# A change to a kernel

A Trainium2 kernel in Tile. Each change is traced through the code before it is run; then its result is given, and at the end why.

## The inputs

The reference program's inputs, by name, type and shape:

~~~text
L0_attn_a_x: float32 [4, 512, 128]
L0_attn_a_q_w: float32 [16, 64, 128]
L0_attn_a_q_b: float32 [16, 1, 64]
L0_attn_a_k_w: float32 [16, 64, 128]
L0_attn_a_k_b: float32 [16, 1, 64]
L0_attn_a_v_w: float32 [16, 64, 128]
L0_attn_a_v_b: float32 [16, 1, 64]
L0_attn_a_l_w: float32 [128, 1024]
L0_attn_a_l_b: float32 [1, 128]
L0_attn_b_w_attn: float32 [384, 128]
L0_attn_b_w_proj: float32 [128, 128]
L0_ffn_Wr: float32 [128, 16]
L0_ffn_Wg: float32 [16, 128, 64]
L0_ffn_Wu: float32 [16, 128, 64]
L0_ffn_Wd: float32 [16, 64, 128]
L0_ffn_Sg: float32 [128, 128]
L0_ffn_Su: float32 [128, 128]
L0_ffn_Sd: float32 [128, 128]
L1_attn_a_slope_rate: float32 [8, 1, 1]
L1_attn_a_qkvu_w: float32 [512, 128]
L1_attn_a_qkvu_b: float32 [512]
L1_attn_a_out_w: float32 [128, 128]
L1_attn_a_out_b: float32 [128]
L1_attn_a_theta: float32 [8, 1, 16]
L1_attn_b_w_norm_in: float32 [128]
L1_attn_b_w_norm_out: float32 [128]
L1_attn_b_router_w1: float32 [128, 64]
L1_attn_b_router_w2: float32 [64, 3]
L1_attn_b_router_b2: float32 [3]
L1_attn_b_ttt_w1: float32 [128, 32]
L1_attn_b_ttt_b1: float32 [32]
L1_attn_b_ttt_w2: float32 [32, 32]
L1_attn_b_ttt_b2: float32 [32]
L1_attn_b_lambdas: float32 [8]
L1_attn_b_slr_wq1: float32 [128, 32]
L1_attn_b_slr_wq2: float32 [128, 32]
L1_attn_b_slr_wk1: float32 [128, 32]
L1_attn_b_slr_wk2: float32 [128, 32]
L1_attn_b_slr_wv: float32 [128, 32]
L1_attn_b_slr_wo: float32 [32, 128]
L1_attn_b_slr_lam: float32 []
L1_attn_b_landmarks: float32 [64, 128]
L1_attn_b_mix_w: float32 [256, 128]
L1_attn_b_bus_compress: float32 [128, 128]
L1_attn_b_bus_expand: float32 [128, 128]
L1_attn_b_bus_publish: float32 [128, 128]
L1_ffn_W1: float32 [512, 128]
L1_ffn_b1: float32 [512]
L1_ffn_W2: float32 [128, 512]
L1_ffn_b2: float32 [128]
L2_attn_a_Wq: float32 [128, 128]
L2_attn_a_bq: float32 [128]
L2_attn_a_Wk: float32 [128, 128]
L2_attn_a_bk: float32 [128]
L2_attn_a_Wv: float32 [128, 128]
L2_attn_a_bv: float32 [128]
L2_attn_a_Wo: float32 [128, 128]
L2_attn_a_bo: float32 [128]
L2_attn_a_beta: float32 [1]
L2_attn_b_in_proj_w: float32 [512, 128]
L2_attn_b_conv_w: float32 [256, 4]
L2_attn_b_conv_b: float32 [256]
L2_attn_b_x_proj_w: float32 [96, 256]
L2_attn_b_dt_proj_w: float32 [256, 64]
L2_attn_b_dt_proj_b: float32 [256]
L2_attn_b_A_log: float32 [256, 16]
L2_attn_b_D: float32 [256]
L2_attn_b_out_proj_w: float32 [128, 256]
L2_ffn_gate_w: float32 [8, 128]
L2_ffn_gate_b: float32 [8]
L2_ffn_w1: float32 [8, 128, 176]
L2_ffn_b1: float32 [8, 176]
L2_ffn_w3: float32 [8, 128, 176]
L2_ffn_b3: float32 [8, 176]
L2_ffn_w2: float32 [8, 176, 128]
L2_ffn_b2: float32 [8, 128]
L2_ffn_sw1: float32 [128, 176]
L2_ffn_sb1: float32 [176]
L2_ffn_sw3: float32 [128, 176]
L2_ffn_sb3: float32 [176]
L2_ffn_sw2: float32 [176, 128]
L2_ffn_sb2: float32 [128]
L3_attn_a_qkv_w: float32 [128, 384]
L3_attn_a_qkv_b: float32 [384]
L3_attn_a_out_w: float32 [128, 128]
L3_attn_a_out_b: float32 [128]
L3_attn_b_in_proj_w: float32 [128, 512]
L3_attn_b_conv_w: float32 [256, 1, 4]
L3_attn_b_conv_b: float32 [256]
L3_attn_b_x_proj_w: float32 [256, 96]
L3_attn_b_dt_proj_w: float32 [64, 256]
L3_attn_b_dt_proj_b: float32 [256]
L3_attn_b_A_log: float32 [256, 16]
L3_attn_b_D_param: float32 [256]
L3_attn_b_out_proj_w: float32 [256, 128]
L3_ffn_wf: float32 [128, 128]
L3_ffn_uf: float32 [128, 128]
L3_ffn_bf: float32 [128]
L3_ffn_wi: float32 [128, 128]
L3_ffn_ui: float32 [128, 128]
L3_ffn_bi: float32 [128]
L3_ffn_wc: float32 [128, 128]
L3_ffn_uc: float32 [128, 128]
L3_ffn_bc: float32 [128]
L3_ffn_wo: float32 [128, 128]
L3_ffn_uo: float32 [128, 128]
L3_ffn_bo: float32 [128]
L3_ffn_in_c: float32 [128]
~~~

## The kernel

This version passes the check below. Parts that the changes do not touch are left out, as marked.

~~~python
from contextlib import ExitStack
import numpy as np
import concourse.bacc as bacc
import concourse.bass as bass
import concourse.tile as tile
from concourse import mybir
from concourse.bass_utils import run_bass_kernel_spmd
from concourse.masks import make_identity
F32 = mybir.dt.float32
AF = mybir.ActivationFunctionType
ALU = mybir.AluOpType
AX = mybir.AxisListType
# ... lines 13 to 22 left out
LATE = ("L2a", "L2f", "L2b", "L3a", "L3f", "L3b")
# ... lines 24 to 26 left out
        self.at = {}
# ... lines 28 to 35 left out
        self.at[name] = (group, off, a.shape)
# ... lines 37 to 64 left out
def pack(i):
# ... lines 66 to 71 left out
    pk.add("const", "aug_q", (p % 32 == 8).astype(np.float32)[:, None])
# ... lines 73 to 91 left out
    for n, at in (("q", 0), ("k", 128)):
# ... lines 93 to 99 left out
    for n, at in (("q", 0), ("k", 128)):
# ... lines 101 to 203 left out
    def at(self, n, f, *a):
        self.todo.setdefault(n, []).append((f, a))
# ... lines 206 to 208 left out
class Net:
    def __init__(self, ctx, tc, pk, dram):
# ... lines 211 to 242 left out
        for n, v in (("1e-5", 1e-5), ("1e-6", 1e-6), ("f32", 1.1920929e-07)):
            self.eps[n] = cp.tile([P, 1], F32, name="eps" + n.replace("-", "_"))
# ... lines 245 to 255 left out
    def load_late(self):
        if "L2a" not in self.w:
            late = self.ctx.enter_context(self.tc.tile_pool(name="late", bufs=1))
            self.load(late, *LATE)
            self.load_rows(late, "late")
    def W(self, name):
        g, off, (r, c) = self.pk.at[name]
        return self.w[g][:r, off : off + c]
# ... lines 264 to 274 left out
    def rsqrt(self, out, in_, eps, scale=1.0):
        self.nc.scalar.activation(out, in_, AF.Sqrt, bias=self.eps[eps], scale=scale)
        self.nc.vector.reciprocal(out, out)
    def transposed(self, pp, tag, outT, tok, pin=False):
        ps = pp.tile([P, CB, P], F32, tag=tag, name="ps_tr")
# ... lines 280 to 284 left out
    def moments(self, b, keep=lambda i: i):
# ... lines 286 to 290 left out
    def normed(self, b0, b1, keep=lambda i: i):
# ... lines 292 to 294 left out
    def roots(self, b0, b1, keep=lambda i: i):
# ... lines 296 to 301 left out
    def centred(self, b, keep=lambda i: i):
# ... lines 303 to 338 left out
    def add_to_x(self, b, ps, keep=lambda i: i):
# ... lines 340 to 342 left out
    def top2(self, sp, p, probs, n):
# ... lines 344 to 348 left out
        for _ in range(2):
# ... lines 350 to 373 left out
    def L0a(self):
        nc, tc = self.nc, self.tc
        LAG = 6
# ... lines 377 to 380 left out
        ):
            xT, rest = self.norm(pp)
            rest()
# ... lines 384 to 393 left out
            def key(m):
# ... lines 395 to 398 left out
                nc.scalar.activation(k[m], ps, AF.Identity, bias=kb[:, pr : pr + 1])
# ... lines 400 to 437 left out
            def sums(n):
# ... lines 439 to 450 left out
                if j == CB - 1:
                    ct[m] = rp.tile([P, S], F32, tag="ct", name="ct", bufs=13)
                    nc.vector.tensor_copy(ct[m], pc[m])
                    if m % 8 == 7:
                        for i in range(CB):
                            plan.at(n + LAG + 1 + 4 * i, output, m // 8, i)
# ... lines 457 to 483 left out
            for n in range(0, 32 * B + LAG + 16, 2):
# ... lines 485 to 487 left out
                if 0 <= n - LAG < 32 * B:
                    sums(n - LAG)
                    sums(n - LAG + 1)
                plan.run(n)
                plan.run(n + 1)
    def experts(
        self, pools, NH, last, weighed, n, wide, gates, hidden, w2, rest, bias=False
    ):
        nc, tc = self.nc, self.tc
        sp, rp, pp, dp = pools
        LAG = 12
# ... lines 499 to 506 left out
        plan = Plan()
        def turn(b):
            bs = slice(b * S, b * S + S)
            self.transposed(pp, "u", cwT[:, bs], cw[:, CB * b : CB * b + CB], pin=True)
            nc.sync.dma_start(dram[:, bs], cwT[off : off + n, bs])
# ... lines 512 to 540 left out
                        hc[b][:r, m, j * P : j * P + P],
                        w2[:r, m * D : m * D + D],
                        start=m == 0,
                        stop=m == NH - 1,
                        pin=True,
                    )
            if k == 1:
                self.add_to_x(b, po[b])
        groups = (weighed + 3) // 4
        for b in range(B):
            for k in range(groups):
                at = max(NH * b + min(4 * k + 4, weighed), LAG + 2 * k)
                plan.at(at - 3, fetch, b, k)
                plan.at(at, weigh, b, k)
            at = max(at, NH * b + NH - 1) + 2
            plan.at(at, output, b, 0)
            plan.at(at + 1, output, b, 1)
        for b in range(B):
            at = max(NH * b - 9, 2)
            if b > 0:
                plan.at(at, gates, b, cw[:, CB * b : CB * b + CB, off : off + n])
            plan.at(at + 6 if b > 0 else 6, turn, b)
        plan.at(1, rest)
        for at, f, *a in self.extra:
            plan.at(at, f, *a)
        self.extra = ()
        gates(0, cw[:, :CB, off : off + n])
        for m in range(NH * B + 4):
            if m < NH * B:
                b, k = divmod(m, NH)
                if k == 0:
                    hc[b] = rp.tile([P, NH, S], F32, name="hc", bufs=2)
                    if bias:
                        nc.gpsimd.memset(hc[b][32:64, NH - 1], 0.0)
                hidden(b, k, hc[b])
            plan.run(m)
    def L0f(self):
        nc, tc = self.nc, self.tc
        with (
            tc.tile_pool(name="l0f_s", bufs=1) as sp,
            tc.tile_pool(name="l0f_r", bufs=3) as rp,
            tc.tile_pool(name="l0f_p", bufs=4, space=PSUM) as pp,
            tc.tile_pool(name="l0f_d", bufs=1, space=DRAM) as dp,
        ):
            xT, rest = self.norm(pp)
            wg, wu, wd = self.W("f0_Wg"), self.W("f0_Wu"), self.W("f0_Wd")
            def gates(b, cw):
                pl = pp.tile([P, CB, 16], F32, tag="u", name="ps_l")
                for j in range(CB):
                    c = b * S + j * P
                    self.mm(pl[:, j], xT[:, c : c + P], self.W("f0_wr"), pin=True)
                pr = self.softmax_tok(rp, pl, 16)
                t2 = self.top2(rp, pr, pr, 16)
                nc.vector.tensor_copy(cw, t2)
            def hidden(b, m, hc):
                xb, cs = xT[:, b * S : b * S + S], slice(m * P, m * P + P)
                pg = pp.tile([P, S], F32, tag="mm", name="ps_g")
                self.mm(pg, wg[:, cs], xb, pin=True)
                pu = pp.tile([P, S], F32, tag="u", name="ps_u")
                self.mm(pu, wu[:, cs], xb, pin=True)
                sg = rp.tile([P, S], F32, name="sg")
                nc.scalar.activation(sg, pg, AF.Silu)
                nc.vector.tensor_tensor(hc[:, m], sg, pu, ALU.mult)
            self.experts((sp, rp, pp, dp), 9, P, 8, 16, 64, gates, hidden, wd, rest)
    def L0b(self):
        nc, tc = self.nc, self.tc
        SC = 8.0**-0.5
        NK, DROP = 448, S - 391
        BIG = 3.0e38
        with ExitStack() as es:
            sp = es.enter_context(tc.tile_pool(name="l0b_s", bufs=1))
            pp = es.enter_context(tc.tile_pool(name="l0b_p", bufs=7, space=PSUM))
            xT, rest = self.norm(pp)
            rp = es.enter_context(tc.tile_pool(name="l0b_r", bufs=3))
            q = [sp.tile([P, NT], F32, name=f"q{g}") for g in range(4)]
            k = [sp.tile([P, NT], F32, name=f"k{g}") for g in range(4)]
            def bank(name, shape=(P, S)):
                return pp.tile(list(shape), F32, tag="mm", name=name)
            def keep(i):
                tc.keep_in_program_order(i)
# ... lines 621 to 628 stand in the diff
                self.mm(ps, self.W("b0_kw")[:, g * P : g * P + P], xT[:, bs], pin=True)
                keep(nc.vector.tensor_scalar(k[g][:, bs], ps, self.W("aug_k"), None, ALU.add))
            tri = sp.tile([P, S], F32, name="tri")
            nc.gpsimd.memset(tri, 0.0)
            nc.gpsimd.affine_select(
                out=tri[:, S - P :],
                in_=tri[:, S - P :],
                compare_op=ALU.is_ge,
                fill=NEG,
                base=0,
                pattern=[[-1, P]],
                channel_multiplier=1,
            )
            zb = [sp.tile([P, 4, 63], F32, name=f"zb{n}") for n in range(4)]
            for t in zb:
                nc.gpsimd.memset(t, 0.0)
            vt = [
                self.xn.rearrange("p (j q) (h r) -> p j (q h) r", j=CB, r=32),
                sp.tile([P, CB, 16, 32], F32, name="v1"),
            ]
            def clear(t):
                nc.gpsimd.memset(t, 0.0)
                nc.gpsimd.memset(t[:, :, :, 8:9], 1.0)
            clear(vt[1])
            nmt = [sp.tile([P, CB, 4, 32], F32, name=f"nm{n}") for n in range(2)]
            for t in nmt:
                nc.gpsimd.memset(t, 0.0)
            steps = [(b, g, j) for b in range(B) for g in range(4) for j in (3, 2, 1, 0)]
            imp, ez = {}, {}
            def weights(n):
                b, g, j = steps[n]
                w = (j + 1) * P
                sc = [bank("ps_s") for _ in range(4)]
                for i in range(4):
                    r = slice(32 * i, 32 * i + 32)
                    self.mm(
                        sc[i][:, :w],
                        q[g][r, b * S + j * P : b * S + j * P + P],
                        k[g][r, b * S : b * S + w],
                        pin=True,
                    )
                z = rp.tile([P, 4], F32, tag="z", name="z")
                mx = rp.tile([P, 4], F32, tag="mx", name="mx")
                e = rp.tile([P, 4, S], F32, tag="e", name="e", bufs=5)
                for i in range(4):
                    red = nc.vector.tensor_tensor_reduce(
                        e[:, i, :w],
                        sc[i][:, :w],
                        tri[:, S - w :],
                        -1.0,
                        BIG,
                        ALU.add,
                        ALU.min,
                        mx[:, i : i + 1],
                    )
                    keep(red)
                    nc.scalar.activation(
                        e[:, i, :w],
                        e[:, i, :w],
                        AF.Exp,
                        bias=mx[:, i : i + 1],
                        scale=-1.0,
                        accum_out=z[:, i : i + 1],
                    )
                ez[n] = e, z
            def invert(n):
                keep(nc.vector.reciprocal(zb[n % 4][:, :, 31], ez[n][1]))
            def importance(n):
                b, g, j = steps[n]
                half, w, c = b // 2, (j + 1) * P, 4 * b + g
                if n % 32 == 0:
                    imp[half] = pp.tile([P, S], F32, tag="o", name="imp", bufs=1)
                e, zt = ez.pop(n)[0], zb[n % 4]
                for i in range(4):
                    self.mm(
                        imp[half][32 * i : 32 * i + 32, :w],
                        zt[:, i, 31 - c : 63 - c],
                        e[:, i, :w],
                        start=n % 32 == 0,
                        stop=n % 32 == 31,
                        pin=True,
                    )
            def choose(half):
                neg = sp.tile([P, 456], F32, name="neg")
                mask = sp.tile([P, S], F32, name="mask")
                nc.gpsimd.memset(neg[:, NK:], BIG)
                nc.gpsimd.memset(neg[:, NK + 7 :], NEG)
                nc.gpsimd.memset(mask[:, NK:], 0.0)
                keep(
                    nc.vector.tensor_scalar(
                        neg[:, NK - 1 :: -1], imp[half][:, :NK], -1.0 / S, None, ALU.mult
                    )
                )
                for _ in range((DROP + 7) // 8):
                    yield
                    m8 = rp.tile([P, 8], F32, tag="m8", name="m8")
                    keep(nc.vector.max(out=m8, in_=neg))
                    keep(
                        nc.vector.match_replace(
                            out=neg, in_to_replace=m8, in_values=neg, imm_value=-BIG
                        )
                    )
                nc.vector.tensor_scalar(
                    mask[:, :NK], neg[:, NK - 1 :: -1], -2.0e38, NEG, ALU.is_lt, ALU.mult
                )
                for b in (2 * half, 2 * half + 1):
                    for g in range(4):
                        nc.sync.dma_start(
                            k[g][8:P:32, b * S : b * S + S], mask[4 * b + g : P : 32, :]
                        )
            def largest(n, i):
                b, g, j = split(n)
                sc = bank("ps_s")
                r = slice(32 * i, 32 * i + 32)
                self.mm(
                    sc,
                    q[g][r, b * S + j * P : b * S + j * P + P],
                    k[g][r, b * S : b * S + S],
                    pin=True,
                )
                nm = nmt[n // 4 % 2]
                keep(
                    nc.vector.tensor_reduce(
                        nm[:, j, i, 9:10], sc, AX.X, ALU.max, negate=True
                    )
# ... lines 754 to 791 stand in the diff
                pt = bank("ps_t", (P, CB, P))
                for j in range(CB):
                    self.tr(pt[:, j], nm[:, j].rearrange("p i r -> p (i r)"))
                qb = q[g][:, b * S : b * S + S]
# ... lines 796 to 801 stand in the diff
                    c = b * S + j * P
                    self.mm(pv[:, j], xT[:, c : c + P], self.W("b0_vw"), pin=True)
                nc.scalar.copy(
                    vt[b % 2].rearrange("p j h d -> p (j h) d")[:, :, 0:8],
                    pv.rearrange("p j h d -> p (j h) d"),
                )
            es_, po, o, ots, oTs = {}, {}, {}, {}, {}
            def weigh(n, i):
                b, g, j = split(n)
                kc = b * S + j * P
                sc = bank("ps_st")
                r = slice(32 * i, 32 * i + 32)
                self.mm(sc, k[g][r, kc : kc + P], q[g][r, b * S : b * S + S], pin=True)
                if n not in es_:
                    es_[n] = rp.tile([P, 4, S], F32, tag="e", name="e", bufs=5)
                keep(nc.scalar.activation(es_[n][:, i], sc, AF.Exp))
            def gather(n):
                b, g, j = split(n)
                if j == 0:
                    po[g] = pp.tile([P, S], F32, tag="o", name="ps_o", bufs=1)
                for i in range(4):
                    self.mm(
                        po[g][32 * i : 32 * i + 32, :],
                        vt[b % 2][:, j, 4 * g + i],
                        es_[n][:, i],
                        start=j == 0,
                        stop=j == CB - 1,
                        pin=True,
                    )
                if j == CB - 1:
                    ot = rp.tile([P, S], F32, tag="ot", name="ot", bufs=2)
                    keep(nc.scalar.copy(ot, po[g]))
                    ots[n] = ot
            def divide(n):
                b, g, _ = split(n)
                ot = ots.pop(n)
                if g == 0:
                    o[b] = rp.tile([P, CB, 16, 8], F32, tag="o", name="o", bufs=2)
                pt = bank("ps_ot", (P, CB, 4, 32))
                for j in range(CB):
                    self.tr(pt[:, j], ot[:, j * P : j * P + P])
                rz = rp.tile([P, CB, 4], F32, tag="rz", name="rz")
                keep(nc.vector.reciprocal(rz, pt[:, :, :, 8]))
                keep(
                    nc.vector.tensor_tensor(
                        o[b][:, :, 4 * g : 4 * g + 4],
                        pt[:, :, :, 0:8],
                        rz.unsqueeze(3).to_broadcast([P, CB, 4, 8]),
                        ALU.mult,
                    )
                )
            def turn(b):
                oTs[b] = rp.tile([P, S], F32, tag="oT", name="oT", bufs=2)
                self.transposed(
                    pp, "mm", oTs[b], o[b].rearrange("p j h d -> p j (h d)"), pin=True
                )
            def project(b):
                px = bank("ps_x", (P, CB, D))
                for j in range(CB):
                    self.mm(
# ... lines 862 to 869 stand in the diff
                    plan.at(max(len(stream) - 12, 0), values, a // 16)
                for f, i in zip((weigh, largest) * 4, (1, 0, 3, 2, 0, 1, 2, 3)):
                    n = a if f is weigh else a + LAG
                    if n < 64:
                        stream.append((f, n, i))
                m = len(stream)
                if (a + LAG) % 4 == 3 and a + LAG < 64:
                    plan.at(m + 4, into_q, a + LAG)
                if a % 2:
                    plan.at(m + 2, gather, a - 1)
                    plan.at(m + 2, gather, a)
                if a % 4 == 3:
                    plan.at(m + 8, divide, a)
# ... lines 883 to 895 stand in the diff
        sp = self.l1a.enter_context(self.tc.tile_pool(name="l1a_c", bufs=1))
        TWO_PI = 2.0 * np.pi
        C1 = 6.28125
        C2 = float((np.float32(TWO_PI - C1).view(np.int32) & np.int32(-4096)).view(np.float32))
        C3 = float(np.float32(TWO_PI - C1 - C2))
        MAGIC = 12582912.0
        self.trig = [sp.tile([P, S], F32, name=f"trig{g}") for g in range(2)]
        th = sp.tile([P, 2, S], F32, name="th")
        kf = sp.tile([P, S], F32, name="kf")
        tri = sp.tile([P, P], F32, name="tri1")
        self.mask = sp.tile([P, 8, P], F32, name="mask")
        self.own = sp.tile([P, 4, 16], F32, name="own")
        self.past = sp.tile([P, 2], F32, name="past")
        self.vt = [sp.tile([P, CB, 8, 32], F32, name=f"v{n}") for n in range(2)]
        self.wt = [sp.tile([P, 2, CB, 4, 32], F32, name=f"w{n}") for n in range(2)]
        slope = self.row("a1_slope")
        head = sp.tile([P, 4], F32, name="head")
        sl = sp.tile([P, 2, 4], F32, name="sl")
        def angles(g):
            t = th[:, g]
            nc.gpsimd.tensor_scalar(
                t, self.row("pos"), self.W("a1_theta")[:, g : g + 1], None, ALU.mult
            )
            nc.vector.tensor_scalar(
                kf, t, float(np.float32(1.0 / TWO_PI)), self.W("turn"), ALU.mult, ALU.add
            )
            nc.vector.tensor_scalar(kf, kf, MAGIC, MAGIC, ALU.add, ALU.subtract)
            for c in (C1, C2, C3):
                nc.vector.scalar_tensor_tensor(t, kf, -c, t, ALU.mult, ALU.add)
            nc.vector.tensor_scalar(t, t, self.W("phase"), 3.1415925, ALU.add, ALU.min)
            nc.vector.tensor_scalar(t, t, -3.1415925, None, ALU.max)
        def rotations():
            for g in range(2):
                i = nc.scalar.activation(self.trig[g], th[:, g], AF.Sin)
                self.tc.keep_in_program_order(i)
        def zeros():
            for t in self.vt + self.wt:
                nc.gpsimd.memset(t, 0.0)
            nc.gpsimd.memset(tri, 1.0)
            nc.gpsimd.affine_select(
                out=tri,
                in_=tri,
                compare_op=ALU.is_ge,
                fill=0.0,
                base=0,
                pattern=[[1, P]],
                channel_multiplier=-1,
            )
            nc.gpsimd.tensor_tensor(
                self.mask,
                tri.unsqueeze(1).to_broadcast([P, 8, P]),
                slope.unsqueeze(2).to_broadcast([P, 8, P]),
                ALU.mult,
            )
            nc.vector.tensor_reduce(
                head, self.ident.rearrange("p (g e) -> p g e", e=32), AX.X, ALU.add
            )
            nc.vector.tensor_copy(self.own, head.unsqueeze(2).to_broadcast([P, 4, 16]))
        def exps():
            m = self.mask.rearrange("p h t -> p (h t)")
            for o, i in ((m, m), (sl.rearrange("p g h -> p (g h)"), slope)):
                i = nc.scalar.activation(o, i, AF.Exp)
                self.tc.keep_in_program_order(i)
            nc.vector.tensor_tensor(sl, sl, head.unsqueeze(1).to_broadcast([P, 2, 4]), ALU.mult)
            nc.vector.tensor_reduce(self.past, sl, AX.X, ALU.add)
        self.extra = ((7, zeros), (18, exps), (21, angles, 0), (24, angles, 1), (29, rotations))
    def L1a(self):
        nc, tc = self.nc, self.tc
        with ExitStack() as es:
            pp = es.enter_context(tc.tile_pool(name="l1a_p", bufs=2, space=PSUM))
            rp = es.enter_context(tc.tile_pool(name="l1a_r", bufs=2))
            self.tern = rp.tile([P, 513], F32, name="tern", bufs=1)
            keep = tc.keep_in_program_order
            trig, mask, vt, wt = self.trig, self.mask, self.vt, self.wt
            own = self.own.rearrange("p h d -> p (h d)").unsqueeze(1).to_broadcast([P, 8, 64])
            past, xT = self.past, self.xT
            vb = self.row("a1_vb").rearrange("p (h d) -> p h d", h=8)
            qk, kt, u, em, gt, sq, st, ps_st, pv = {}, {}, {}, {}, {}, {}, {}, {}, {}
            def turned(b):
                self.transposed(
                    pp, "mm", xT[:, b * S : b * S + S], self.xn[:, CB * b : CB * b + CB], pin=True
                )
            def features(b, n, g):
                ps = pp.tile([P, S], F32, tag="mm", name="ps_qk")
# ... lines 980 to 986 left out
            def values(b):
# ... lines 988 to 991 left out
                keep(
                    nc.vector.tensor_tensor(
                        vt[b % 2].rearrange("p j h d -> p j h d")[:, :, :, 0:16],
# ... lines 995 to 999 left out
            def gate(b):
                u[b] = rp.tile([P, 2, S], F32, name="u")
                for g in range(2):
# ... lines 1003 to 1009 left out
                    keep(
                        nc.scalar.activation(
                            u[b][:, g], ps, AF.Identity, bias=self.W("a1_ub")[:, g : g + 1]
# ... lines 1013 to 1021 left out
            def products(b):
                ps_st[b] = pp.tile([P, 2, CB, 4, 16], F32, tag="mm", name="ps_st")
                for g in range(2):
                    for j in range(CB):
                        self.mm(
                            ps_st[b][:, g, j],
                            kt[b][:, g, j],
                            vt[b % 2][:, j, 4 * g : 4 * g + 4, 0:16],
# ... lines 1030 to 1059 left out
            def within(b, g):
                sc = [pp.tile([P, 2, S], F32, tag="sc", name="ps_s") for _ in range(2)]
# ... lines 1062 to 1081 left out
            def sums(b):
                gt[b] = rp.tile([P, 2, S], F32, name="gt", bufs=3)
                sq[b] = rp.tile([P, 2, S], F32, name="sq", bufs=3)
                for g in range(2):
                    ps = pp.tile([P, S], F32, tag="o", name="ps_o")
                    for j in range(CB):
# ... lines 1088 to 1096 left out
                        for i in range(4):
                            self.mm(
                                ps[32 * i : 32 * i + 32, js],
                                vt[b % 2][:, j, 4 * g + i],
# ... lines 1101 to 1106 left out
            def output(b):
# ... lines 1108 to 1119 left out
                keep(
                    nc.scalar.activation(
                        rs, pm, AF.Sqrt, bias=self.eps["1e-6"], scale=1.0 / D
# ... lines 1123 to 1189 left out
        nc.vector.tensor_reduce(h, w, AX.X, ALU.add, apply_absolute_value=True)
        self.mm(ps, self.ones, h, pin=True)
# ... lines 1192 to 1195 left out
    def L1f(self):
# ... lines 1197 to 1202 left out
        ):
            xT, rest = self.norm(pp, self.there)
            for b in range(B):
# ... lines 1206 to 1222 left out
                if b == 0:
                    rest()
    def row_softmax(self, sp, out, ps, n, scale, name):
# ... lines 1226 to 1229 left out
        nc.vector.tensor_reduce(m, ps, AX.X, ALU.max, negate=True)
        nc.vector.tensor_scalar(m, m, scale, None, ALU.mult)
        nc.scalar.activation(out, ps, AF.Exp, bias=m, scale=scale, accum_out=z)
        nc.vector.reciprocal(z, z)
        nc.vector.tensor_scalar(out, out, z, None, ALU.mult)
    def L1b(self):
        nc, tc = self.nc, self.tc
        SC, EPS, LAG = 32.0**-0.5, 1.1920929e-07, 3
# ... lines 1238 to 1241 left out
        ):
            def bank(name, shape, tag="mm", bufs=2):
                return pp.tile(shape, F32, tag=tag, name=name, bufs=bufs)
# ... lines 1245 to 1250 left out
            def roots(b0, b1):
                cs = slice(CB * b0, CB * b1)
                var = mv[:, cs, 1]
                nc.scalar.activation(rs[:, 0, cs], var, AF.Sqrt, bias=tiny, scale=1.0 + EPS)
                nc.scalar.activation(rs[:, 1, cs], var, AF.Sqrt, bias=self.eps["1e-5"])
                nc.vector.reciprocal(rs[:, :, cs], rs[:, :, cs])
            def centred(out, b, k, eng):
                for c in range(CB * b, CB * b + CB):
# ... lines 1259 to 1266 left out
                    if eng is nc.gpsimd:
                        tc.keep_in_program_order(i)
            route = sp.tile([P, B], F32, name="route")
            def turn(b):
# ... lines 1271 to 1274 left out
                i = nc.scalar.activation(
                    xT[:, b * S : b * S + S],
                    ps.rearrange("p j t -> p (j t)"),
                    AF.Identity,
                    scale=self.W("b1_wni"),
# ... lines 1280 to 1285 left out
            q, k, v, ema, a, aT, cT, mixed, y, t = ({} for _ in range(10))
            def project(b):
                bs = slice(b * S, b * S + S)
                ps = bank("ps_q", [64, S])
                self.mm(ps, self.W("b1_q"), xT[:, bs], pin=True)
                q[b] = rp.tile([64, S], F32, name="q")
                nc.scalar.mul(q[b], ps, SC)
                ps = bank("ps_k", [64, S])
                self.mm(ps, self.W("b1_k"), xT[:, bs], pin=True)
# ... lines 1295 to 1373 left out
            def finish(b0):
                m2 = ms[:, CB * b0 : CB * b0 + 2 * CB]
                self.rsqrt(m2, m2, "f32", scale=1.0 / D)
# ... lines 1377 to 1401 left out
            def router1():
# ... lines 1403 to 1406 left out
                nc.scalar.activation(th, ps, AF.Tanh, scale=0.5)
# ... lines 1408 to 1469 left out
            for n in range(NC + 6):
# ... lines 1471 to 1474 left out
                if 0 <= n - LAG < NC:
                    turn_scores(n - LAG)
# ... lines 1477 to 1494 left out
    def L2a(self):
# ... lines 1496 to 1501 left out
        ):
            def bank(name, tag, bufs=1, shape=(P, S)):
                return pp.tile(list(shape), F32, tag=tag, name=name, bufs=bufs)
            ident = self.ident
            wd = sp.tile([P, 2, P], F32, name="wd")
            be = sp.tile([P, 2], F32, name="be")
# ... lines 1508 to 1510 left out
            for m, n in enumerate("qk"):
# ... lines 1512 to 1532 left out
            xT, rest = self.norm(pp)
            a, num, den = {}, {}, {}
            def project(b):
                xb = xT[:, b * S : b * S + S]
                for m, n in enumerate("qk"):
                    ps = bank("ps_d", "mm", 2)
                    self.mm(ps, wd[:, m], xb, pin=True)
                    for o in range(2):
                        t = rp.tile([P, S], F32, tag=f"{n}{o}", name="p" + n)
                        nc.scalar.activation(
                            t, ps, AF.Sigmoid, bias=bd[:, m, o : o + 1], scale=be[:, o : o + 1]
# ... lines 1544 to 1548 left out
                nc.scalar.activation(a["v", b], ps, AF.Identity, bias=self.W("a2_vb"))
# ... lines 1550 to 1592 left out
            rest()
# ... lines 1594 to 1604 left out
    def L2f(self):
        nc, tc = self.nc, self.tc
        NH = 13
# ... lines 1608 to 1612 left out
        ):
            xT, rest = self.norm(pp)
# ... lines 1615 to 1627 left out
            def hidden(b, m, hc):
# ... lines 1629 to 1635 left out
                nc.scalar.activation(t[:n], p1[:n], AF.Identity, bias=b1[:n, m : m + 1])
# ... lines 1637 to 1641 left out
            if f:
                def bank(name):
                    return pp.tile([P, S], F32, tag="u", name=name)
                self.extra = tuple(
                    (at, f[n], *a, bank)
                    for at, n, *a in (
# ... lines 1648 to 1660 left out
                        (37, "rest", 0),
                        (38, "rest", 1),
# ... lines 1663 to 1670 left out
            self.experts(
                (sp, rp, pp, dp), NH, 48, 11, 8, 176, gates, hidden, w2, rest, bias=True
            )
    def mamba_ahead(self, g, spare):
        nc, tc = self.nc, self.tc
        keep = tc.keep_in_program_order
        sp = self.m0.enter_context(tc.tile_pool(name=g + "_c", bufs=1))
        dp = self.m0.enter_context(tc.tile_pool(name=g + "_d0", bufs=1, space=DRAM))
        w = {n: self.W(f"{g}_{n}") for n in ("in", "cb", "xp", "dw", "db", "al", "d", "ow")}
# ... lines 1680 to 1754 left out
        def step(c, bank):
# ... lines 1756 to 1760 left out
            if not spare:
                keep(nc.scalar.activation(e[c], e[c], AF.Exp, scale=-1.0))
        def half(t, c):
            return t[:, c] if spare else t[c]
        def exps(bank):
            keep(nc.scalar.activation(e, e, AF.Exp, scale=-1.0))
            self.prime(AF.Silu)
        def log(e, wl, ln, by_act=False):
            if by_act:
                keep(nc.scalar.activation(wl, e, AF.Identity, bias=ones[:, 0:1]))
# ... lines 1771 to 1777 left out
        def rest(c, bank):
            l, v = half(ln, c), half(wl, c)
            for o, x, y, op in (
                (l, l, v, ALU.subtract),
                (dl[:, c], dl[:, c], l, ALU.add),
                (du[:, c], dl[:, c], u[:, c], ALU.mult),
            ):
                keep((nc.gpsimd if c else nc.vector).tensor_tensor(o, x, y, op))
            nc.sync.dma_start(dram[0][:, c], dl[:, c])
        copy = nc.vector.tensor_copy
        return {
# ... lines 1789 to 1801 left out
            "rest": rest,
# ... lines 1803 to 1809 left out
        ps = bank("ps_tr").rearrange("p (j t) -> p j t", j=CB)
# ... lines 1811 to 1816 left out
    def mamba_conv(self, ps, wc, b, c, taps=(3, 2, 1, 0)):
# ... lines 1818 to 1826 left out
    def mamba(self, g):
        nc, tc = self.nc, self.tc
        LAG, SPREAD, AHEAD, FETCH = 4, 2, 3, 5
        with ExitStack() as es:
# ... lines 1831 to 1842 left out
            def bank(name):
                return pp.tile([P, S], F32, tag="mm", name=name)
            def prepare(b):
# ... lines 1846 to 1848 left out
                for c in range(2):
# ... lines 1850 to 1853 left out
                    nc.scalar.activation(
                        raw[:, c], ps, AF.Identity, bias=w["cb"][:, c : c + 1]
# ... lines 1856 to 1898 left out
                nc.scalar.activation(e, e, AF.Exp, scale=-1.0)
                nc.scalar.activation(w1, e, AF.Identity, bias=ones[:, 0:1])
                nc.scalar.activation(ln, w1, AF.Ln)
                nc.scalar.activation(w1, w1, AF.Identity, bias=ones[:, 1:2])
# ... lines 1903 to 1908 left out
                for c in range(2):
                    for k, (o, x, y, op) in enumerate(steps):
# ... lines 1911 to 1942 left out
            def decay(n):
                b, c, i, h = place(n)
                for t in range(2):
# ... lines 1946 to 1951 left out
                    keep(
                        nc.scalar.activation(
                            da[n][:, t, t:], src[:, t:], AF.Exp, scale=am[:, at : at + 1]
# ... lines 1955 to 1974 left out
            def read(n):
                b, c, i, _ = place(n)
# ... lines 1977 to 2024 left out
            for n in range(16 * B + 10):
# ... lines 2026 to 2033 left out
                if n + AHEAD < 16 * B:
                    decay(n + AHEAD)
# ... lines 2036 to 2038 left out
                for _ in range(pace.get(n, 1)):
                    next(ahead, None)
                m = n - 1 - LAG
# ... lines 2042 to 2052 left out
    def L3a(self):
        nc, tc = self.nc, self.tc
        H = S // 2
        with ExitStack() as es:
# ... lines 2057 to 2077 left out
            same = sp.tile([P, 16, 8], F32, name="same")
# ... lines 2079 to 2104 left out
            f, ex, v, km, em, wt, kc, r, rz, pv, po, ps = ({} for _ in range(12))
            def bank(name, shape, tag="mm", bufs=2):
                return pp.tile(list(shape), F32, tag=tag, name=name, bufs=bufs)
# ... lines 2108 to 2125 left out
            def only(b, i):
                km[b, i] = rp.tile([P, S], F32, tag="km", name="km", bufs=8)
                keep(nc.scalar.activation(km[b, i], f[b, 1], AF.Copy, scale=ith[:, i : i + 1]))
# ... lines 2129 to 2170 left out
            def scores(b, i):
                sc = [bank("ps_s", (P, 2, CB, P), "sc") for _ in range(2)]
# ... lines 2173 to 2310 left out
    def L3f(self):
        nc, tc = self.nc, self.tc
        keep = tc.keep_in_program_order
# ... lines 2314 to 2317 left out
        ):
# ... lines 2319 to 2321 left out
            def bank(name):
                return pp.tile([P, S], F32, tag="mm", name=name)
# ... lines 2324 to 2395 left out
            if f:
# ... lines 2397 to 2407 left out
                f["rest"](0, bank)
# ... lines 2409 to 2412 left out
                self.late = (
                    (0, f["step"], 1),
                    (1, f["log"], 1),
                    (1, f["rest"], 1),
# ... lines 2417 to 2427 left out
def kernel(**inputs):
# ... lines 2429 to 2436 left out
    with tile.TileContext(nc) as tc, ExitStack() as ctx:
# ... lines 2438 to 2440 left out
        for i, s in enumerate(STAGES):
# ... lines 2442 to 2468 left out
~~~

## The check

Each version is built for the chip and then run in the instruction-level simulator with its race detector on. The run must end, and the outputs must be finite and agree with the reference within bounds. A version can fail by a data race, a semaphore race, a deadlock, NaN or inf, wrong values, a read of memory that it has not written, or a refusal by the build. The simulator fills memory that was never written with NaN and refuses most reads of bytes that still belong to an earlier tile. Tile gives a tile its slot at its first write; tiles of one tag take their slots in the order in which the code first writes them, while other ready work may be reordered; a deadlock over slots is found when the kernel is built.

## Change 1, to the kernel above

~~~diff
--- before.py
+++ after.py
@@ -621,8 +621,10 @@
             def project_q(b, g, ps):
                 bs = slice(b * S, b * S + S)
                 self.mm(ps, self.W("b0_qw")[:, g * P : g * P + P], xT[:, bs], pin=True)
-                nc.scalar.activation(
-                    q[g][:, bs], ps, AF.Identity, bias=self.W("aug_q"), scale=SC
+                keep(
+                    nc.vector.tensor_scalar(
+                        q[g][:, bs], ps, SC, self.W("aug_q"), ALU.mult, ALU.add
+                    )
                 )
             def project_k(b, g, ps):
                 bs = slice(b * S, b * S + S)
@@ -754,38 +756,6 @@
                 )
             def split(n):
                 return n // 16, n // 4 % 4, n % 4
-            later = {}
-            for g in range(4):
-                project_q(0, g, bank("ps_qk"))
-                project_k(0, g, bank("ps_qk"))
-                for h, f in enumerate((project_q, project_k)):
-                    later[4 * g + 2 * h + 1] = f, 1, g
-                    later[4 * g + h + 16] = f, 2, g
-                    later[4 * g + h + 18] = f, 3, g
-            choice = iter(())
-            AHEAD = 3
-            for n in range(64 + 3):
-                if n < 64:
-                    weights(n)
-                if n == 2:
-                    rest()
-                    clear(vt[0])
-                if 1 <= n <= 64:
-                    invert(n - 1)
-                if n >= 64:
-                    for i in range(4):
-                        largest(n - 64, i)
-                if n >= 3:
-                    importance(n - 3)
-                if n == 34:
-                    choice = choose(0)
-                if n in later:
-                    f, b, g = later[n]
-                    f(b, g, bank("ps_qk"))
-                next(choice, None)
-            for _ in choice:
-                pass
-            choice = choose(1)
             def into_q(n):
                 b, g, _ = split(n)
                 nm = nmt[n // 4 % 2]
@@ -796,6 +766,45 @@
                 keep(
                     nc.vector.tensor_tensor(qb, qb, pt.rearrange("p j t -> p (j t)"), ALU.add)
                 )
+            later = {}
+            project_q(0, 0, bank("ps_qk"))
+            project_k(0, 0, bank("ps_qk"))
+            for g in range(4):
+                for h, f in enumerate((project_q, project_k)):
+                    if g:
+                        later[4 * g + 2 * h - 4] = f, 0, g
+                    later[4 * g + 2 * h + 1] = f, 1, g
+                    later[4 * g + h + 16] = f, 2, g
+                    later[4 * g + h + 18] = f, 3, g
+            choice = iter(())
+            LATE = 4
+            LAG = 5
+            for n in range(64 + LATE):
+                if n < 64:
+                    weights(n)
+                if n == 2:
+                    rest()
+                    clear(vt[0])
+                if 2 <= n <= 65:
+                    invert(n - 2)
+                if 62 <= n < 62 + LAG:
+                    largest(n - 62, 0)
+                    if n == 66:
+                        into_q(3)
+                    for i in range(1, 4):
+                        largest(n - 62, i)
+                if n >= LATE:
+                    importance(n - LATE)
+                if n == 31 + LATE:
+                    choice = choose(0)
+                if n in later:
+                    f, b, g = later[n]
+                    f(b, g, bank("ps_qk"))
+                if n < 36 or n % 3 < 2:
+                    next(choice, None)
+            for _ in choice:
+                pass
+            choice = choose(1)
             def values(b):
                 pv = bank("ps_v", (P, CB, 16, 8))
                 for j in range(CB):
@@ -862,8 +871,7 @@
                         px[:, j], oTs[b][:, j * P : j * P + P], self.W("b0_pw"), pin=True
                     )
                 self.add_to_x(b, px)
-            LAG = 5
-            stream = [(largest, n, i) for n in range(AHEAD, LAG) for i in range(4)]
+            stream = []
             plan = Plan()
             for a in range(64):
                 if a % 16 == 0:
@@ -883,13 +891,12 @@
                 if a % 16 == 15:
                     plan.at(m + 13, turn, a // 16)
                     plan.at(m + 18, project, a // 16)
-            plan.at(4 * (4 - AHEAD) + 4, into_q, 3)
             for m in range(len(stream) + 20):
                 plan.run(m)
                 if m < len(stream):
                     f, n, i = stream[m]
                     f(n, i)
-                    if f is largest and i == 3:
+                    if f is largest and i == 3 and m >= 16:
                         next(choice, None)
     def ahead_of_L1a(self):
         nc = self.nc
~~~

### Trace

1. The diff, in order.
 - `project_q`: a ScalarE Identity becomes a kept VectorE `tensor_scalar` from PSUM `ps` into `q[g][:, bs]`.
 - The old projection and `weights` loop goes, with `AHEAD = 3`. `into_q` now sits above the new loop.
 - New loop: only g=0 of batch 0 is projected up front. `later` gains the keys `4g+2h-4`. `LATE = 4`, `LAG = 5`, invert lags by 2, `largest(0..4)` runs at n=62..66, `into_q(3)` runs at n=66, and `next(choice)` is paced. Tags touched include `mm` (7 banks), `o` (1 bank), `e` (5) and `z` (3), beside the four `zb` tiles.
 - `stream = []` replaces a stream that began with 8 `largest` items.
 - `plan.at(..., into_q, 3)` goes, and the stream's `next(choice)` gains `m >= 16`.

2. `project_q` operands. The result is `ps*SC + aug_q`, the same affine as before. The input is fp32 PSUM, the output is SBUF, and `aug_q` is a [P,1] scalar. There is one PSUM tensor input, which the Trainium skill's PSUM page allows. This is legal.

3. Does every `later` entry precede its first reader? Keys `4g+2h-4` for g=1..3 are 0,2,4,6,8,10. Keys `4g+2h+1` are 1,3,...,15. Batch 2 takes 16,17,20,21,24,25,28,29 and batch 3 takes 18,19,22,23,26,27,30,31. No key collides. `weights(4)` needs g=1 (n=0,2), `weights(8)` needs g=2 (4,6), `weights(12)` needs g=3 (8,10). `weights(16)` needs batch 1 g=0 (1,3). All are met.

4. Slots of `e`, `z` and `zb`. `weights(n)` writes `e` number n into the slot of n-5, whose reader `importance(n-5)` was issued at step n-1. Its `z` reuses the slot of n-3, read by `invert(n-3)` at step n-1. `zb[(n-2)%4]` at step n was last read by `importance(n-6)` at step n-2. `importance(n-4)` follows `invert(n-4)` of step n-2. Last trips: invert(63) at n=65 and importance(63) at n=67, the last value of `range(68)`. The counts close.

5. First use of bank `o`. `importance(31)` runs at n=35, then `choice = choose(0)`, and since 35<36 `next` runs its first part at once: the kept `tensor_scalar` that reads `imp[0]`. `importance(32)` at n=36 makes `imp[1]` and writes after that read in the code. `DROP` = 512-391 = 121, so there are (121+7)//8 = 16 yields and 17 `next` calls are needed. After n=35 come 36,37,39,40,..., and the sixteenth of these is n=58. There the mask is written and the DMAs into `k` for batches 0 and 1 are issued. `largest(0,0)` comes at n=62, so it sees the mask. Batches 0 and 1 were last read by `weights` at n=31.

6. Is `into_q(3)` at n=66 in time? `largest(3, i)` ended at n=65, all in `nmt[0]`; `largest(4, ...)` uses `nmt[1]`. The stream goes on at `a + LAG` = 5, and `weigh(0, ...)` comes after. Its name is defined before use.

7. Second use of bank `o`. `imp[1]` is finished by `importance(63)` at n=67. Its reader is in the first part of `choose(1)`, and `choice = choose(1)` only makes the generator; nothing is issued until a `next`. The next tile of tag `o`, `bufs=1`, is `po[g] = pp.tile(... tag="o" ...)` in `gather`. Which is issued first?
 Each `a` appends 8 items: weigh 1, largest 0, weigh 3, largest 2, weigh 0, largest 1, weigh 2, largest 3. So `largest` with i==3 stands at m = 7, 15, 23, 31. The condition `m >= 16` refuses 7 and 15, so the first `next(choice)` is at m=23.
 For a=1, `m = len(stream)` = 16, and `plan.at(m + 2, gather, a - 1)` puts gather(0) and gather(1) at 18. `plan.run(18)` precedes stream item 18. Gather(0) therefore writes `po[0]` five stream places before the read of `imp[1]` is issued.

8. The version before, for comparison: its 8 leading `largest` items gave i==3 at m=3, so `choose(1)` read `imp[1]` at m=3, while its first gathers stood at 24+2 = 26. The order has been reversed.

9. Can the late read still run first? A tile's slot is freed only after all its accessors, and `imp[1]` has the accessor `keep(nc.vector.tensor_scalar(neg[:, NK - 1 :: -1], imp[half][:, :NK], ...))`. Gather(0)'s first matmul needs that slot, so it must come after this VectorE read. Could the scheduler hoist the read past the gather? Items 19, 21 and 23 are `largest(7, 2)`, `largest(7, 1)` and `largest(7, 3)`. Each has a matmul with `pin=True`, issued after gather(0)'s pinned matmuls on TensorE, and a `keep(nc.vector.tensor_reduce(...))` on its result. Those kept reductions precede the kept `tensor_scalar` on VectorE.
 The cycle is: gather(0) matmul waits for the slot of `imp[1]`; the slot waits for the `tensor_scalar` at m=23; that waits by kept order for the reduction of item 19; that needs item 19's matmul; that is pinned behind gather(0). The body of `mm` is left out, so `pin` is taken by its name and use as keeping program order on TensorE.

10. Do other tags offer a way out? Tag `o` in `pp` is one bank, and 7 `mm` banks plus it fill all 8. The SBUF tile tagged `o` in `divide` belongs to `rp`, another pool. A second slot does not exist.

11. The remaining places. `choose(1)` has from m=23, one `next` per 8 items, 17 calls: it ends at m = 23+128 = 151. `largest` of batch 2 begins at n=32, so a=27, item index 8*27+1 = 217. The mask would be in time if the stream got that far. `values(0)` is planned at 0 and writes `vt[0]`, cleared at n=2; it raises no fault.

12. Weighing. Operands, `later`, the rings of `e`, `z` and `zb`, and the timing of both masks hold. The single fault is the order on the one-bank tag `o`: the first `po` is written at m=18 while the last read of `imp[1]` is issued at m=23, behind pinned matmuls and kept reductions. It does not depend on timing, and the build's slot scheduling should meet it before any simulation. The forecast is a deadlock over slots.

Verdict before the run: it deadlocks (chance of passing: 4 in 100).

### Result

The version deadlocked.

~~~text
DeadlockException: Deadlock detected!
Tile ps_o_4920 (needed by I-4921, InstMatmult from kernel.py::268) is waiting for a slot of tag 'o' of pool 'l0b_p' (bufs=1); all of that tag's slots are held by imp_4063.
If the tiles on a line above must be live at the same time, raise bufs= for their tag or give some of them another tag.
  line 2444, in kernel: with tile.TileContext(nc) as tc, ExitStack() as ctx:
~~~

## Trying a fix

Step 7 found it, and step 9 closes the cycle. `ps_o_4920` is `po[0]` in `gather`, and `imp_4063` is `imp[1]`, holder of the one slot of tag `o` in `l0b_p`. The threshold `m >= 16` puts the last read at m=23, behind the gather at 18.

~~~diff
--- before.py
+++ after.py
@@ -897,5 +897,5 @@
                     f, n, i = stream[m]
                     f(n, i)
-                    if f is largest and i == 3 and m >= 16:
+                    if f is largest and i == 3 and m >= 8:
                         next(choice, None)
     def ahead_of_L1a(self):
~~~

The first `next(choice)` moves to m=15, three places before the gathers at 18, so the kept read of `imp[1]` depends only on work issued earlier. The start still skips m=7, so a delay remains. Seventeen calls end at 15+128=143, before `largest(32, 0)` at 217. No tile is added. The remaining risk is a fault that the deadlock hid, in the new early loop or in left-out lines; the recount of its rings shows none. Chance of passing: 91 in 100.

The patched version passed the check.

The pass confirms that issuing the first part of `choose(1)` at m=15, ahead of the gathers at 18, removes the deadlock; the patched version was not run on a chip. It cures the fault. What it gives up is one eight-item step of the added delay: the calls begin at m=15, not 23, and still skip m=7. The chain through items 19 to 23 was not tested alone, nor was each threshold.

## Why change 1 failed

The rule comes from Tile's slot allocation: with `bufs=1`, a new tile of a tag can be written only after every accessor of the old one. The last accessor must therefore not be ordered behind that first write. `choice = choose(1)` makes only a generator, so the place of a `next` decides where its read stands.

Before the change no threshold on `m` refused a `next`, and the 8 leading `largest` items gave one at m=3, while the first gather stood at 26. By the count, the fault needs both edits. Without the leading items and without the threshold, the first `next` stands at m=7, before 18. With the leading items and `m >= 16`, it stands at m=23, before 26.

On a chip. The build stops while the instructions are being ordered, so no program exists and nothing reaches a chip.

The trace in hindsight. The verdict before the run was right, and step 7 decided it. Step 8's figures recount: m=3 and 24+2 = 26. In step 5 the pairs 36/37 to 57/58 make sixteen calls, so n=58 stands. Step 7's "Each `a` appends 8 items" is too wide: from a=59 on, `a + LAG` reaches 64 and only the 4 `weigh` items are appended. The places that step uses lie far earlier, so its conclusion stands. Step 11's 23+128 = 151 holds for 17 calls from m=23; in the patched version they end at 15+128 = 143, still before item 217. Step 9 took `pin` by its name because the body of `mm` is left out. The deadlock and the later pass settle that the place of the read decides, but not each link of the chain through items 19 to 23. The passes of steps 2 to 6 are supported by the patched version, which keeps those lines and passed.

To carry over. When a generator holds the last read of a tile and the `next` calls are delayed or the stream before them is shortened, count the place of the `next` that issues this read and the place of the first write of the tile that needs the same slot. With one slot that is the next tile of the tag. Kept or pinned work must not order the read behind that write.
